# A change to a kernel

A Trainium2 kernel in raw Bass. Each change is traced through the code before it is run; then its result is given, and at the end why.

## The inputs

The reference program's inputs, by name, type and shape:

~~~text
L0_attn_x: float32 [1, 2048, 128]
L0_attn_W_q: float32 [128, 1024]
L0_attn_W_k: float32 [128, 1024]
L0_attn_W_v: float32 [128, 1024]
L0_attn_W_o: float32 [1024, 128]
L0_ffn_router_w: float32 [8, 128]
L0_ffn_expert_bias: float32 [8]
L0_ffn_w1: float32 [8, 256, 128]
L0_ffn_w3: float32 [8, 256, 128]
L0_ffn_w2: float32 [8, 128, 256]
L0_ffn_sw1: float32 [2, 256, 128]
L0_ffn_sw3: float32 [2, 256, 128]
L0_ffn_sw2: float32 [2, 128, 256]
L1_attn_A_log: float32 [128, 16]
L1_attn_W_delta: float32 [128, 128]
L1_attn_W_B: float32 [128, 16]
L1_attn_W_C: float32 [128, 16]
L1_attn_ln_gamma: float32 [128]
L1_attn_ln_beta: float32 [128]
L1_attn_W_ctx: float32 [128, 128]
L1_attn_context_scale: float32 []
L1_attn_W_imp: float32 [128, 128]
L1_ffn_Wr: float32 [128, 8]
L1_ffn_W1: float32 [8, 128, 512]
L1_ffn_b1: float32 [8, 512]
L1_ffn_W2: float32 [8, 512, 128]
L1_ffn_b2: float32 [8, 128]
~~~

## The kernel

This version passes the check below. Parts that the changes do not touch are left out, as marked.

~~~python
from contextlib import ExitStack
import concourse.bass as bass
from concourse import mybir
P = 128
D = 128
T = 2048
NT = T // P
GT = 4
G = GT * P
NG = NT // GT
H, DK = 16, 64
NP = H // 2
E0, NSH, HID = 8, 2, 256
NS = 16
LAG = 3
RS = 4
E1, FF = 8, 512
NF = FF // P
EPS = 1e-5
EULER = 2.718281828459045
ARENA = 20480
F32 = mybir.dt.float32
BF16 = mybir.dt.bfloat16
F32R = mybir.dt.float32r
U32 = mybir.dt.uint32
ALU = mybir.AluOpType
ACT = mybir.ActivationFunctionType
AX = mybir.AxisListType
STAGE1 = ("q0", "q1", "k0", "k1", "v0", "v1", "kt0", "kt1", "a0", "a1", "a2", "a3")
JOBS = ("w0", "w1", "q0", "q1", "b0", "b1", "b2", "b3", "k0", "k1", "wt0", "wt1",
        "v0", "v1", "o0", "o1", "kt0", "kt1", "a0", "a1", "a2", "a3", "y")
RING = 6
def bank_of(job):
    return JOBS.index(job) % RING
def use_of(slot, job, last=NT):
    b = bank_of(job)
    mine = [j for j in JOBS if bank_of(j) == b]
    first = [j for j in mine if j in STAGE1]
    if isinstance(slot, int) and slot == 0:
        return first.index(job) + 1
    if isinstance(slot, int) and slot == last:
        mine_last = [j for j in mine if j not in STAGE1]
        return len(first) + (last - 1) * len(mine) + mine_last.index(job) + 1
    return (slot - 1) * len(mine) + (len(first) + mine.index(job) + 1)
class Steps:
    def __init__(self, eng, sem, base=0):
        self.eng, self.sem, self.base, self.n = eng, sem, base, 0
    def mark(self, ins):
        ins.then_inc(self.sem, 1)
        self.n += 1
    def wait(self):
        self.eng.wait_ge(self.sem, self.base + self.n)
def sandwich(nc, a, out):
    with ExitStack() as ctx:
        def sb(name, shape, dt=F32):
            return ctx.enter_context(nc.sbuf_tensor(name, shape, dt))
        def sem(name):
            return ctx.enter_context(nc.semaphore(name))
        bank = [ctx.enter_context(nc.psum_tensor(f"bank{i}", [P, G], F32)) for i in range(8)]
# ... lines 60 to 67 left out
        xn = sb("xn", [P, NT, D])
        xT = sb("xT", [P, T])
        n_stats = sb("n_stats", [P, NT, 6])
        n_mv = sb("n_mv", [P, NT, 2])
# ... lines 72 to 75 left out
        r_var = sb("r_var", [P, GT])
        r_rstd = sb("r_rstd", [P, GT])
        r_val = sb("r_val", [P, GT, D])
        r_new = sb("r_new", [P, GT, D])
        m_stats = sb("m_stats", [P, GT, 6])
        m_mv = sb("m_mv", [P, GT, 2])
        m_var = sb("m_var", [P, GT])
        m_rstd = sb("m_rstd", [P, GT])
        Wq = sb("Wq", [P, H * DK])
        Wk = sb("Wk", [P, H * DK])
        Wv = sb("Wv", [P, H * DK])
        Wo = sb("Wo", [P, NP, D])
        w1T = sb("w1T", [P, E0 + NSH, HID])
        w3T = sb("w3T", [P, E0 + NSH, HID])
        w2T = sb("w2T", [P, E0 + NSH, 2, D])
        routerT = sb("routerT", [P, E0])
        bias = sb("bias", [P, NT, E0])
        logit = sb("logit", [P, NT, E0])
        hit = sb("hit", [P, NT, E0])
        pick = sb("pick", [P, 2, NT, E0])
        top = sb("top", [P, 2, NT])
        place = sb("place", [P, 2, NT])
        gate = sb("gate", [P, 4, NT])
        combine = sb("combine", [P, NT, E0])
        W_delta = sb("W_delta", [P, D])
# ... lines 101 to 128 left out
        arena = attention_only.enter_context(nc.sbuf_tensor("arena", [P, ARENA], F32))
        at = [0]
        def part(n):
            at[0] += n
            assert at[0] <= ARENA
            return arena[:, at[0] - n:at[0]]
        xt = [part(P) for _ in range(2)]
        q_pad = [part(NP * 2 * P).rearrange("p (n r t) -> p n r t", n=NP, r=2) for _ in range(2)]
        v_tok = [part(H * DK) for _ in range(2)]
        k_T = part(NP * P)
        k_tok = part(H * DK)
# ... lines 140 to 148 left out
        def mx(name, shape, dt=F32):
            return mixture_only.enter_context(nc.sbuf_tensor(name, shape, dt))
# ... lines 151 to 181 left out
        ident_in, mask_in = sem("ident_in"), sem("mask_in")
        wq_in, wk_in, wv_in = sem("wq_in"), sem("wk_in"), sem("wv_in")
        wo_in = sem("wo_in")
        moe_in = sem("moe_in")
        ssm_in = sem("ssm_in")
        wr_in = sem("wr_in")
        const_set = sem("const_set")
        n_step = sem("n_step")
        n_var_ready = sem("n_var_ready")
        n_rstd_ready = sem("n_rstd_ready")
        xn_ready = sem("xn_ready")
        xT_filled = sem("xT_filled")
        xT_ready = sem("xT_ready")
        filled = [sem(f"filled{b}") for b in range(RING)]
        drained = [sem(f"drained{b}") for b in range(RING)]
        xt_ready = sem("xt_ready")
        pad_zeroed = sem("pad_zeroed")
        S_updated, S_copied = sem("S_updated"), sem("S_copied")
        C_updated, C_copied = sem("C_updated"), sem("C_copied")
        y_step = sem("y_step")
        r_var_ready = sem("r_var_ready")
        r_rstd_ready = sem("r_rstd_ready")
        m_var_ready = sem("m_var_ready")
        m_rstd_ready = sem("m_rstd_ready")
        xn_row_ready = sem("xn_row_ready")
        logit_filled = sem("logit_filled")
        w_hi_ready, w_split_ready = sem("w_hi_ready"), sem("w_split_ready")
        x_split_step, x_split_ready = sem("x_split_step"), sem("x_split_ready")
        route_step = sem("route_step")
# ... lines 211 to 274 left out
        def _(sp):
            def load_x(g):
                sp.dma_start(x[:, GT * g:GT * g + GT, :], x_dram[:, GT * g:GT * g + GT, :]).then_inc(x_in[g], 16)
            load_x(0)
            sp.dma_start(ident[:], a["ident"]).then_inc(ident_in, 16)
            sp.dma_start(Wq[:], a["W_q"]).then_inc(wq_in, 16)
            sp.dma_start(Wk[:], a["W_k"]).then_inc(wk_in, 16)
            sp.dma_start(Wv[:], a["W_v"]).then_inc(wv_in, 16)
            sp.dma_start(mask[:], a["mask"]).then_inc(mask_in, 16)
            for g in range(1, NG):
# ... lines 285 to 308 left out
            for k in range(2):
                sp.dma_start(b2s[0:1, k * D:(k + 1) * D], a["b2"][bass.ds(e[k], 1), :]).then_inc(b2_in, 16)
            for k in range(2):
                sp.dma_start(w1s[:, k, :], a["W1"][bass.ds(e[k], 1)].rearrange("a p f -> p (a f)")).then_inc(w1_in[k], 16)
                sp.dma_start(b1s[:, k, :], a["b1"][bass.ds(e[k], 1)].rearrange("a p f -> p (a f)")).then_inc(b1_in, 16)
            for k in range(2):
                sp.dma_start(w2s[:, k, :], a["W2"][bass.ds(e[k], 1)].rearrange("a p f -> p (a f)")).then_inc(w2_in[k], 16)
            for g in range(NG):
                sp.wait_ge(x_final, g + 1)
# ... lines 318 to 320 left out
        def _(pool):
# ... lines 322 to 333 left out
            for g in range(NG):
                t = slice(GT * g, GT * g + GT)
                pool.wait_ge(n_var_ready, g + 1)
                pool.tensor_tensor(n_rstd[:, t], n_var[:, t], neg_half[:, 0:GT], ALU.pow).then_inc(n_rstd_ready, 1)
            def result_rstd(n, cols):
                pool.wait_ge(r_var_ready, n + 1)
                pool.tensor_tensor(r_rstd[:, 0:cols], r_var[:, 0:cols], neg_half[:, 0:cols],
                                   ALU.pow).then_inc(r_rstd_ready, 1)
            def next_rstd(n, cols):
                pool.wait_ge(m_var_ready, n + 1)
                pool.tensor_tensor(m_rstd[:, 0:cols], m_var[:, 0:cols], neg_half[:, 0:cols],
                                   ALU.pow).then_inc(m_rstd_ready, 1)
# ... lines 346 to 348 left out
            def lower_part(e):
                pool.wait_ge(w_hi_ready, e + 1)
                for full, hi, lo in ((w1T, w1_hi, w1_lo), (w3T, w3_hi, w3_lo)):
                    ins = pool.tensor_tensor(lo[:, e, :], full[:, e, :], hi[:, e, :].bitcast(F32), ALU.subtract)
                ins.then_inc(w_split_ready, 1)
# ... lines 354 to 365 left out
            def state_group(g):
                for n in range(NS):
                    step = g * NS + n
                    pool.wait_ge(scan_done, step + 1)
                    pool.tensor_tensor(state[:, n:n + 1], hs[:, n % RS, G - 1:G], ones[:, 0:1],
                                       ALU.mult).then_inc(state_saved, 1)
                    pool.wait_ge(C_copied_out, step + 1)
                    if not (isinstance(step, int) and step < RS):
                        pool.wait_ge(yacc_done, step - (RS - 1))
                    pool.tensor_tensor(hc[:, n % RS, :], hs[:, n % RS, :], c_sb[:, n % RS, :],
                                       ALU.mult).then_inc(hc_done, 1)
# ... lines 377 to 390 left out
            pool.tensor_tensor(dif[:, 1:2], euler[0:1, 0:1], dif[:, 0:1], ALU.pow).then_inc(dexp_ready, 1)
            with pool.Fori(0, NG) as g:
                result_rstd(g + (NT + 2 * NG), GT)
        @block.tensor
        def _(pe):
            def input_transposes(layer, groups, after=None):
                for g in groups:
                    n = NG * layer + g
                    if layer == 0:
                        pe.wait_ge(xn_ready, g + 1)
                    else:
                        pe.wait_ge(xn_row_ready, GT * (g + 1))
                    if n >= 2:
                        pe.wait_ge(xT_ready, n - 1)
                    for k in range(GT):
                        last = pe.transpose(bank[6 + g % 2][:, k * P:(k + 1) * P], xn[:, GT * g + k, :], ident[:])
                    last.then_inc(xT_filled, 1)
                    if after and g:
                        after(g - 1)
                if after:
# ... lines 411 to 413 left out
            def attention_slot(s, odd, first=False, last=False, inter=True):
                now, old = odd, 1 - odd
                def bank_free(job):
                    n = use_of(s, job)
                    if not (isinstance(n, int) and n == 1):
                        pe.wait_ge(drained[bank_of(job)], n - 1)
                def copied(slot, job):
                    pe.wait_ge(drained[bank_of(job)], use_of(slot, job))
                def done(job, ins):
                    ins.then_inc(filled[bank_of(job)], 1)
                def w_job(w):
                    job = f"w{w}"
                    bank_free(job)
                    if w == 0:
                        copied(s - 1, "a1")
                        copied(s - 1, "kt0")
                        copied(s - 1, "kt1")
                    else:
                        copied(s - 1, "a2")
                        copied(s - 1, "a3")
                    if inter:
                        pe.wait_ge(S_copied, s - 1)
                    b = bank[bank_of(job)]
                    for i in range(4):
                        p = 4 * w + i
                        for r in range(2):
                            h = 2 * p + r
                            ins = pe.matmul(b[DK * r:DK * r + DK, i * P:(i + 1) * P], k_tok[:, h * DK:(h + 1) * DK],
                                            a_T[:, h * P:(h + 1) * P], start=(i == 0), stop=not inter,
                                            skip_group_check=True)
                    if inter:
                        for i in range(4):
                            p = 4 * w + i
                            ins = pe.matmul(b[:, i * P:(i + 1) * P], S_sb[:, p, :], q_T[old][:, p * P:(p + 1) * P],
                                            start=False, stop=True, skip_group_check=True)
                    done(job, ins)
                def state_update(target, keys, values, sem_done):
                    for p in range(NP):
                        for r in range(2):
                            h = 2 * p + r
                            ins = pe.matmul(target[DK * r:DK * r + DK, p * DK:(p + 1) * DK],
                                            keys[:, h * DK:(h + 1) * DK], values[:, h * DK:(h + 1) * DK],
                                            start=(not inter and p == 0), stop=True, skip_group_check=True)
                    ins.then_inc(sem_done, 1)
                def projection(job, w_sb):
                    bank_free(job)
                    for i in range(4):
                        p = 4 * int(job[-1]) + i
                        ins = pe.matmul(bank[bank_of(job)][:, i * P:(i + 1) * P], w_sb[:, p * P:(p + 1) * P],
                                        xt[now], start=True, stop=True)
                    done(job, ins)
                def scores(job, keys, queries):
                    for i in range(2):
                        p = 2 * int(job[-1]) + i
                        ins = pe.matmul(bank[bank_of(job)][:, i * 2 * P:(i + 1) * 2 * P], keys[:, p * P:(p + 1) * P],
                                        queries[:, p, :, :].rearrange("p r t -> p (r t)"), start=True, stop=True)
                    done(job, ins)
                def turn(job, src):
                    for i in range(4):
                        p = 4 * int(job[-1]) + i
                        ins = pe.transpose(bank[bank_of(job)][:, i * P:(i + 1) * P], src[:, p * P:(p + 1) * P], ident[:])
                    done(job, ins)
                if not first:
                    w_job(0)
                    w_job(1)
                    if not last:
                        if not inter:
                            pe.wait_ge(xT_ready, NG)
                        state_update(bank[6], k_tok, k_tok, S_updated)
                if not last:
                    pe.wait_ge(xt_ready, s + 1)
                    if first:
                        pe.wait_ge(wq_in, 16)
                    projection("q0", Wq)
                    projection("q1", Wq)
                if not first:
                    for n in range(4):
                        bank_free(f"b{n}")
                        if n < 3:
                            copied(s, f"w{n // 2}")
                        scores(f"b{n}", w_T, q_pad[old])
                if not last:
                    if first:
                        pe.wait_ge(wk_in, 16)
                    projection("k0", Wk)
                    projection("k1", Wk)
                if not first:
                    bank_free("wt0")
                    turn("wt0", w_T)
                    bank_free("wt1")
                    turn("wt1", w_T)
                if not last:
                    if first:
                        pe.wait_ge(wv_in, 16)
                    for n in range(2):
                        bank_free(f"v{n}")
                        done(f"v{n}", pe.matmul(bank[bank_of(f"v{n}")][:], xt[now], Wv[:, n * G:(n + 1) * G],
                                                start=True, stop=True))
                if not first:
                    for n in range(2):
                        job = f"o{n}"
                        bank_free(job)
                        copied(s, f"b{2 * n}")
                        copied(s, f"b{2 * n + 1}")
                        if n == 0:
                            copied(s - 1, "v0")
                            copied(s - 1, "v1")
                        if inter:
                            pe.wait_ge(C_copied, s - 1)
                        b = bank[bank_of(job)]
                        for i in range(4):
                            p = 4 * n + i
                            for r in range(2):
                                h = 2 * p + r
                                ins = pe.matmul(b[DK * r:DK * r + DK, i * P:(i + 1) * P],
                                                v_tok[old][:, h * DK:(h + 1) * DK], b_T[:, h * P:(h + 1) * P],
                                                start=(i == 0), stop=not inter, skip_group_check=True)
                        if inter:
                            for i in range(4):
                                p = 4 * n + i
                                ins = pe.matmul(b[:, i * P:(i + 1) * P], C_sb[:, p, :],
                                                q_T[old][:, p * P:(p + 1) * P], start=False, stop=True,
                                                skip_group_check=True)
                        done(job, ins)
                    if not last:
                        copied(s, "wt0")
                        copied(s, "wt1")
                        state_update(bank[7], w_tok, v_tok[old], C_updated)
                if not last:
                    bank_free("kt0")
                    copied(s, "k0")
                    turn("kt0", k_T)
                    bank_free("kt1")
                    copied(s, "k1")
                    turn("kt1", k_T)
                    for n in range(4):
                        bank_free(f"a{n}")
                        if n % 2 == 0:
                            copied(s, f"q{n // 2}")
                        scores(f"a{n}", k_T, q_pad[now])
                if not first:
                    bank_free("y")
                    copied(s, "o0")
                    copied(s, "o1")
                    if not inter:
                        pe.wait_ge(wo_in, 16)
                    for p in range(NP):
                        ins = pe.matmul(bank[bank_of("y")][:, 0:D], o_T[:, p * P:(p + 1) * P], Wo[:, p, :],
                                        start=(p == 0), stop=(p == NP - 1))
                    done("y", ins)
            attention_slot(0, 0, first=True)
            input_transposes(0, range(1, NG))
            attention_slot(1, 1, inter=False)
            with pe.Fori(0, (NT - 2) // 2) as i:
                for u in range(2):
                    attention_slot(i * 2 + (2 + u), u)
            attention_slot(NT, 0, last=True)
            def logits(g):
                pe.wait_ge(xT_ready, NG + g + 1)
                for t in range(GT * g, GT * g + GT):
                    ins = pe.matmul(bank[5][:, t * E0:(t + 1) * E0], xT[:, t * P:(t + 1) * P], routerT[:],
                                    start=True, stop=True)
                ins.then_inc(logit_filled, 1)
            pe.wait_ge(moe_in, 16 * 9)
            input_transposes(1, range(NG), logits)
            def expert_out(g, e):
                j = min(e, E0)
                b = bank[4 + j % 2]
                pe.wait_ge(hid_ready, g * 20 + (2 * e + 2))
                if isinstance(g, int) and g == 0 and e == 1:
                    pe.wait_ge(route_step, 1)
                if e <= E0 and not (isinstance(g, int) and g == 0 and j < 2):
                    pe.wait_ge(acc_done, g * (E0 + 1) + (j if j == 0 else j - 1))
                for k in range(GT):
                    for m in range(2):
# ... lines 589 to 592 left out
            def next_transposes(n):
                pe.wait_ge(xn_ready, n + (1 - NG))
                for k in range(GT):
                    ins = pe.transpose(bank[6][:, k * P:(k + 1) * P], xn[:, k, :], ident[:])
                ins.then_inc(xT_filled, 1)
# ... lines 598 to 629 left out
            for g in range(NG):
                pe.wait_ge(xT_ready, 2 * NG + g + 1 if g < 2 else 3 * NG)
                pe.matmul(bank[g][0:96, :], W_BC3[:], xT[:, g * G:(g + 1) * G], start=True, stop=True)
                pe.matmul(bank[4 + g][:], W_delta[:], xT[:, g * G:(g + 1) * G], start=True,
                          stop=True).then_inc(zbc_filled, 1)
            def y_sum(g, n):
                pe.wait_ge(hc_done, g * NS + (n + 1))
                if n == 0 and not isinstance(g, int):
                    pe.wait_ge(yT_ready, g)
                pe.matmul(bank[5][:], ident[:], hc[:, n % RS, :], start=(n == 0), stop=(n == NS - 1),
                          skip_group_check=True).then_inc(yacc_done, 1)
# ... lines 641 to 664 left out
            def tail_in(g):
                pe.wait_ge(yT_ready, g + 1)
                if g >= 2:
                    pe.wait_ge(yn_ready, g - 1)
                for k in range(GT):
                    ins = pe.transpose(bank[g % 2][:, k * P:(k + 1) * P], y_T[:, g * G + k * P:g * G + (k + 1) * P],
                                       ident[:])
                ins.then_inc(ytok_filled, 1)
            tail_in(0)
            tail_in(1)
            for i in range(NG + 2):
# ... lines 676 to 685 left out
                if i >= 2:
                    o = i - 2
                    pe.wait_ge(xn_ready, 2 * NG + o + 1)
                    if o >= 2:
                        pe.wait_ge(xT_ready, 3 * NG + o - 1)
                    for k in range(GT):
                        ins = pe.transpose(bank[4 + o % 2][:, k * P:(k + 1) * P], xn[:, GT * o + k, :], ident[:])
# ... lines 693 to 710 left out
                def out_part(v):
                    pe.wait_ge(w2w_ready, v // NF + 1)
                    pe.wait_ge(gelu_done, g * (2 * NF) + (v + 4) + 1)
                    if v == 0:
                        pe.wait_ge(fv_ready, g + 1)
                    for k in range(GT):
                        ins = pe.matmul(bank[4][:, k * P:(k + 1) * P], hg[v][:, k * P:(k + 1) * P], w2w[:, v, :],
                                        start=(v == 0 and k == 0), stop=(v == 2 * NF - 1), skip_group_check=True)
                    ins.then_inc(yv_done, 1)
# ... lines 720 to 733 left out
        def _(act):
            def input_copies(layer, groups):
                for g in groups:
                    act.wait_ge(xT_filled, NG * layer + g + 1)
                    act.activation(xT[:, g * G:(g + 1) * G], bank[6 + g % 2][:], ACT.Copy).then_inc(xT_ready, 1)
            input_copies(0, [0])
            def tile_input(s, odd):
                act.wait_ge(xT_ready, 1 if isinstance(s, int) and s < GT else NG)
                act.activation(xt[odd], xT[:, s * P:(s + 1) * P] if isinstance(s, int) else xT[:, bass.ds(s * P, P)],
                               ACT.Copy).then_inc(xt_ready, 1)
            def attention_slot(s, odd, first=False, last=False):
                now = odd
                def copy(job, dst):
                    act.wait_ge(filled[bank_of(job)], use_of(s, job))
                    act.activation(dst, bank[bank_of(job)][:], ACT.Copy).then_inc(drained[bank_of(job)], 1)
                def copy_padded(job):
                    act.wait_ge(filled[bank_of(job)], use_of(s, job))
                    p = slice(4 * int(job[-1]), 4 * int(job[-1]) + 4)
                    act.activation(q_T[now][:, p.start * P:p.stop * P], bank[bank_of(job)][:], ACT.Copy)
                    for r in range(2):
                        half = slice(DK * r, DK * r + DK)
                        ins = act.activation(q_pad[now][half, p, r, :],
                                             bank[bank_of(job)][half, :].rearrange("p (n t) -> p n t", n=4), ACT.Copy)
                    ins.then_inc(drained[bank_of(job)], 1)
                if not first:
                    copy("w0", w_T[:, 0:G])
                    copy("w1", w_T[:, G:2 * G])
                if not last:
                    copy_padded("q0")
                    copy_padded("q1")
                    copy("k0", k_T[:, 0:G])
                    copy("k1", k_T[:, G:2 * G])
                if not first:
                    copy("wt0", w_tok[:, 0:G])
                    copy("wt1", w_tok[:, G:2 * G])
                if not last:
                    copy("v0", v_tok[now][:, 0:G])
                    copy("v1", v_tok[now][:, G:2 * G])
                    if not (isinstance(s, int) and s == NT - 1):
                        tile_input(s + 1, 1 - odd)
                if not first:
                    copy("o0", o_T[:, 0:G])
                    copy("o1", o_T[:, G:2 * G])
                if not last:
                    copy("kt0", k_tok[:, 0:G])
                    copy("kt1", k_tok[:, G:2 * G])
            act.wait_ge(pad_zeroed, 2)
            tile_input(0, 0)
            attention_slot(0, 0, first=True)
            input_copies(0, range(1, NG))
            attention_slot(1, 1)
            with act.Fori(0, (NT - 2) // 2 - 1) as i:
                for u in range(2):
                    attention_slot(i * 2 + (2 + u), u)
            attention_slot(NT - 2, 0)
            attention_slot(NT - 1, 1)
            attention_slot(NT, 0, last=True)
            input_copies(1, range(NG))
            def next_copy(g):
                act.wait_ge(xT_filled, g + (2 * NG + 1))
                act.activation(wait_slot[:], neg_half[:, 0:1], ACT.Copy)
                dst = xT[:, g * G:(g + 1) * G] if isinstance(g, int) else xT[:, bass.ds(g * G, G)]
                act.activation(dst, bank[6][:], ACT.Copy).then_inc(xT_ready, 1)
            def expert_group(g):
                for e in range(E0 + NSH):
                    for m in range(2):
                        act.wait_ge(ab_filled, g * 20 + (2 * e + m + 1))
                        if not (isinstance(g, int) and e == 0):
                            act.wait_ge(hid_ready, g * 20 + (2 * e + m - 1))
                        act.activation(sil[:, m, :], bank[2 * m][:], ACT.Silu).then_inc(sil_ready, 1)
                    if e == 8 and not isinstance(g, int):
                        next_copy(g - 1)
            expert_group(0)
            with act.Fori(1, NG) as g:
                expert_group(g)
            next_copy(NG - 1)
# ... lines 810 to 823 left out
            def y_copy(g):
                act.wait_ge(yacc_done, g * NS + NS)
                act.activation(wait_slot[:], neg_half[:, 0:1], ACT.Copy)
                dst = y_T[:, g * G:(g + 1) * G] if isinstance(g, int) else y_T[:, bass.ds(g * G, G)]
                act.activation(dst, bank[5][:], ACT.Copy).then_inc(yT_ready, 1)
            act.wait_ge(delta_ready, NG)
            def state_group(g):
                first = isinstance(g, int)
                for n in range(NS):
                    step = g * NS + n
                    if n == 0:
                        if not first:
                            act.wait_ge(decay_ready, g * NS)
                            act.activation(wait_slot[:], neg_half[:, 0:1], ACT.Copy)
                        act.activation(delta_g, delta[:, bass.ds(g * G, G)], ACT.Copy).then_inc(delta_copied, 1)
                        act.wait_ge(delta_copied, g + 1)
                    act.wait_ge(C_filled, step + 1)
# ... lines 841 to 853 left out
            def normed(dst, src, scale, bias):
                for k in range(GT):
                    ins = act.activation(dst(k), src(k), ACT.Identity, scale=scale[:, k:k + 1], bias=bias[:, k:k + 1])
                return ins
            for i in range(NG + 3):
# ... lines 859 to 881 left out
                if i >= 3:
                    o = i - 3
                    act.wait_ge(xT_filled, 3 * NG + o + 1)
                    act.activation(xT[:, o * G:(o + 1) * G], bank[4 + o % 2][:], ACT.Copy,
                                   accum_out=pool_part[:, o:o + 1]).then_inc(xT_ready, 1)
            act.wait_ge(b1_in, 32)
            with act.Fori(0, NG) as g:
                for v in range(2 * NF):
                    act.wait_ge(hf_filled, g * (2 * NF) + (v + 1))
                    act.wait_ge(yv_done, g * (2 * NF) + v + 1)
                    act.activation(hg[v], bank[v % 4][:], ACT.Gelu,
                                   bias=b1s[:, v // NF, v % NF:v % NF + 1]).then_inc(gelu_done, 1)
        @block.vector
        def _(dve):
            n_steps = Steps(dve, n_step)
            def normalise(g):
                dve.wait_ge(n_rstd_ready, g + 1)
                for k in range(GT):
                    t = GT * g + k
                    ins = dve.tensor_scalar(xn[:, t, :], x[:, t, :], n_mv[:, t, 0:1], n_rstd[:, t:t + 1],
                                            ALU.subtract, ALU.mult)
                ins.then_inc(xn_ready, 1)
            for g in range(NG):
                dve.wait_ge(x_in[g], 16)
                for k in range(GT):
                    ins = dve.bn_stats(n_stats[:, GT * g + k, :], x[:, GT * g + k, :])
                n_steps.mark(ins)
                n_steps.wait()
                for k in range(GT):
                    ins = dve.bn_aggr(n_mv[:, GT * g + k, :], n_stats[:, GT * g + k, :])
                n_steps.mark(ins)
                n_steps.wait()
                dve.tensor_scalar(n_var[:, GT * g:GT * g + GT], n_mv[:, GT * g:GT * g + GT, 1],
                                  EPS, None, ALU.add).then_inc(n_var_ready, 1)
                if g != 1:
                    normalise(max(g - 1, 0))
            normalise(NG - 1)
            def row_stats(steps, srcs, stats, mv, var, var_ready):
                k_all = len(srcs)
                for k, src in enumerate(srcs):
                    ins = dve.bn_stats(stats[:, k, :], src)
                steps.mark(ins)
                steps.wait()
                dve.memset(var[:, 0:k_all], 0.0)
                for k in range(k_all):
                    ins = dve.bn_aggr(mv[:, k, :], stats[:, k, :])
                steps.mark(ins)
                steps.wait()
                dve.tensor_scalar(var[:, 0:k_all], mv[:, 0:k_all, 1], EPS, None, ALU.add).then_inc(var_ready, 1)
            def scaled(dsts, srcs, mv, rstd):
                for k, (dst, src) in enumerate(zip(dsts, srcs)):
                    ins = dve.tensor_scalar(dst, src, mv[:, k, 0:1], rstd[:, k:k + 1], ALU.subtract, ALU.mult)
                return ins
            def result_stats(steps, srcs):
                row_stats(steps, srcs, r_stats, r_mv, r_var, r_var_ready)
            def next_stats(steps, cols):
                row_stats(steps, [r_new[:, k, :] for k in range(cols)], m_stats, m_mv, m_var, m_var_ready)
            dve.wait_ge(mask_in, 16)
            dve.wait_ge(pad_zeroed, 4)
            def attention_slot(s, first=False, last=False):
                def masked(job, dst):
                    dve.wait_ge(filled[bank_of(job)], use_of(s, job))
                    dve.tensor_tensor(dst, bank[bank_of(job)][:], mask[:], ALU.mult)\
                       .then_inc(drained[bank_of(job)], 1)
                def state_copy(dst, src):
                    for r in range(2):
                        half = slice(DK * r, DK * r + DK)
                        ins = dve.tensor_copy(dst[half, :, half], src[half, :].rearrange("p (n c) -> p n c", n=NP))
                    return ins
                if not first and not last:
                    dve.wait_ge(S_updated, s)
                    state_copy(S_sb, bank[6]).then_inc(S_copied, 1)
                if not first:
                    for n in range(4):
                        masked(f"b{n}", b_T[:, n * G:(n + 1) * G])
                    if not last:
                        dve.wait_ge(C_updated, s)
                        state_copy(C_sb, bank[7]).then_inc(C_copied, 1)
                if not last:
                    for n in range(4):
                        masked(f"a{n}", a_T[:, n * G:(n + 1) * G])
                if not first:
                    y = bank[bank_of("y")][:, 0:D]
                    dve.wait_ge(filled[bank_of("y")], use_of(s, "y"))
                    steps = Steps(dve, y_step, (s - 1) * 5)
                    result_stats(steps, [y])
                    dve.wait_ge(r_rstd_ready, s)
                    dve.tensor_scalar(r_val[:, 0, :], y, r_mv[:, 0, 0:1], r_rstd[:, 0:1], ALU.subtract, ALU.mult)\
                       .then_inc(drained[bank_of("y")], 1)
                    dve.wait_ge(drained[bank_of("y")], use_of(s, "y"))
                    row = x[:, s - 1, :] if isinstance(s, int) else x[:, bass.ds(s - 1, 1), :].rearrange("p a d -> p (a d)")
                    steps.mark(dve.tensor_tensor(r_new[:, 0, :], row, r_val[:, 0, :], ALU.add))
                    steps.wait()
                    dve.tensor_scalar(row, r_new[:, 0, :], 1.0, None, ALU.mult)
                    next_stats(steps, 1)
                    dve.wait_ge(m_rstd_ready, s)
                    row_n = xn[:, s - 1, :] if isinstance(s, int) else xn[:, bass.ds(s - 1, 1), :].rearrange("p a d -> p (a d)")
                    scaled([row_n], [r_new[:, 0, :]], m_mv, m_rstd).then_inc(xn_row_ready, 1)
                    assert steps.n == 5, steps.n
            attention_slot(0, first=True)
            attention_slot(1)
            with dve.Fori(2, NT) as s:
                attention_slot(s)
            attention_slot(NT, last=True)
            dve.wait_ge(xn_row_ready, NT)
            dve.wait_ge(moe_in, 16 * 9)
            def upper_parts(e):
                for hi, full in ((w1_hi, w1T), (w3_hi, w3T)):
                    ins = dve.tensor_copy(hi[:, e, :], full[:, e, :])
                ins.then_inc(w_hi_ready, 1)
            def split_x(g):
                cols = slice(g * G, (g + 1) * G)
                x_steps.mark(dve.tensor_copy(xT_hi[:, cols], xT[:, cols]))
                x_steps.wait()
                dve.tensor_tensor(xT_lo[:, cols], xT[:, cols], xT_hi[:, cols].bitcast(F32), ALU.subtract)\
                   .then_inc(x_split_ready, 1)
            x_steps = Steps(dve, x_split_step)
            dve.wait_ge(xT_ready, 2 * NG)
            route = Steps(dve, route_step)
            def step(ins):
                route.mark(ins)
                route.wait()
            def wide(v):
                return v.unsqueeze(2).to_broadcast([P, NT, E0])
            def route_choice(c):
# ... lines 1007 to 1015 left out
                if c == 0:
                    step(dve.scalar_tensor_tensor(out=logit[:], in0=pick[:, 0], scalar=-3e38, in1=logit[:],
                                                  op0=ALU.mult, op1=ALU.add))
                else:
                    dve.tensor_tensor(gate[:, 0, :], top[:, 1, :], top[:, 0, :], ALU.subtract).then_inc(gate_dif, 1)
            def route_weights():
                dve.wait_ge(gate_exp, 1)
                step(dve.tensor_scalar(gate[:, 2, :], gate[:, 1, :], 1.0, None, ALU.add))
                step(dve.reciprocal(gate[:, 2, :], gate[:, 2, :]))
                step(dve.tensor_tensor(gate[:, 3, :], gate[:, 1, :], gate[:, 2, :], ALU.mult))
                step(dve.tensor_tensor(pick[:, 0], pick[:, 0], wide(gate[:, 2, :]), ALU.mult))
                step(dve.tensor_tensor(pick[:, 1], pick[:, 1], wide(gate[:, 3, :]), ALU.mult))
                step(dve.tensor_tensor(combine[:], pick[:, 0], pick[:, 1], ALU.add))
            def new_rows(steps, g, srcs, n_result):
                rows = x[:, g * GT:(g + 1) * GT, :] if isinstance(g, int) else x[:, bass.ds(g * GT, GT), :]
                dve.wait_ge(r_rstd_ready, n_result)
                steps.mark(scaled([r_val[:, k, :] for k in range(GT)], srcs, r_mv, r_rstd))
                steps.wait()
                steps.mark(dve.tensor_tensor(r_new[:], rows, r_val[:], ALU.add))
                steps.wait()
                return dve.tensor_scalar(rows, r_new[:], 1.0, None, ALU.mult)
            moe_rows = [moe_out[:, k, :] for k in range(GT)]
# ... lines 1038 to 1054 left out
            def next_xn(g):
                dve.wait_ge(m_rstd_ready, g + (NT + 1))
                if not isinstance(g, int):
                    dve.wait_ge(xT_filled, g + 2 * NG)
                scaled([xn[:, k, :] for k in range(GT)], [r_new[:, k, :] for k in range(GT)], m_mv, m_rstd)\
                    .then_inc(xn_ready, 1)
# ... lines 1061 to 1111 left out
            for g in range(NG):
                cols = slice(g * G, (g + 1) * G)
                dve.wait_ge(zbc_filled, g + 1)
                head.mark(dve.tensor_copy(bc[:, cols], bank[g][0:96, :]))
                head.wait()
                head.mark(dve.tensor_tensor(bc_rest, bank[g][0:96, :], bc[:, cols], ALU.subtract))
                head.wait()
                head.mark(dve.tensor_copy(bc_mid[:], bc_rest))
                head.wait()
                dve.tensor_copy(bc[32:64, cols], bc_mid[32:64, :])
                dve.tensor_tensor(bc[64:96, cols], bc_rest[64:96, :], bc_mid[64:96, :],
                                  ALU.subtract).then_inc(bc_ready, 1)
            for g in range(NG):
                cols = slice(g * G, (g + 1) * G)
# ... lines 1126 to 1131 left out
                def drive_n(n):
                    if n == 0:
                        dve.wait_ge(dx_ready, g + 1)
                    dve.wait_ge(B_filled, g * NS + (n + 1))
                    if not (first and n < RS):
                        dve.wait_ge(scan_done, g * NS + n - (RS - 1))
                    dve.tensor_tensor(drive[:, n % RS, :], dx[:, bass.ds(g * G, G)], bank[B_bank[n % RS]][:],
                                      ALU.mult).then_inc(drive_done, 1)
# ... lines 1140 to 1155 left out
            def ctx_rows(g):
                return [ctx_v[:, g % 2, k * P:(k + 1) * P] for k in range(GT)]
            def y_rows(g):
                return [bank[g % 2][:, k * P:(k + 1) * P] for k in range(GT)]
            def bias_of(out, mv, rstd):
                return dve.scalar_tensor_tensor(out=out, in0=mv[:, :, 0], scalar=-1.0, in1=rstd,
                                                op0=ALU.mult, op1=ALU.mult)
            for i in range(NG + 2):
# ... lines 1164 to 1166 left out
                if i >= 2:
# ... lines 1168 to 1173 left out
                    tail.mark(dve.tensor_tensor(rows, rows, r_val[:], ALU.add))
                    tail.wait()
                    row_stats(tail, [rows[:, k, :] for k in range(GT)], m_stats, m_mv, m_var, m_var_ready)
                if i < NG:
# ... lines 1178 to 1182 left out
                if 1 <= i <= NG:
                    dve.wait_ge(ctx_drained, i)
                    result_stats(tail, ctx_rows(i - 1))
            dve.wait_ge(xT_ready, 4 * NG)
            pick_steps = Steps(dve, pick_step)
            def pick_do(ins):
                pick_steps.mark(ins)
                pick_steps.wait()
            pick_do(dve.tensor_reduce(pooled[:, 0:1], pool_part[:], AX.X, ALU.add))
            dve.tensor_scalar(pooled[:, 1:2], pooled[:, 0:1], 1.0 / T, None, ALU.mult).then_inc(pooled_ready, 1)
# ... lines 1193 to 1195 left out
            dve.max_index(idx8[:], top8[:], lg[:]).then_inc(idx_ready, 1)
            dve.tensor_tensor(dif[:, 0:1], top8[:, 1:2], top8[:, 0:1], ALU.subtract).then_inc(dif_ready, 1)
            dve.wait_ge(dexp_ready, 1)
            pick_do(dve.tensor_scalar(dif[:, 2:3], dif[:, 1:2], 1.0, None, ALU.add))
# ... lines 1200 to 1202 left out
            for g in range(NG):
                cols = slice(g * G, (g + 1) * G)
                xf_steps.mark(dve.tensor_copy(xT_hi[:, cols], xT[:, cols]))
                xf_steps.wait()
                dve.tensor_tensor(xT_lo[:, cols], xT[:, cols], xT_hi[:, cols].bitcast(F32), ALU.subtract)\
                   .then_inc(xf_split_ready, 1)
            w1s_steps = Steps(dve, w1s_step)
            for k in range(2):
                dve.wait_ge(w1_in[k], 16)
                w1s_steps.mark(dve.tensor_copy(w1s_hi[:, k, :], w1s[:, k, :]))
                w1s_steps.wait()
                dve.tensor_tensor(w1s_lo[:, k, :], w1s[:, k, :], w1s_hi[:, k, :].bitcast(F32), ALU.subtract)\
                   .then_inc(w1s_split_ready, 1)
# ... lines 1216 to 1228 left out
            with dve.Fori(0, NG) as g:
# ... lines 1230 to 1237 left out
                steps.mark(scaled([r_val[:, k, :] for k in range(GT)], f_rows, r_mv, r_rstd))
                steps.wait()
                rows = x[:, bass.ds(g * GT, GT), :]
                dve.tensor_tensor(rows, rows, r_val[:], ALU.add).then_inc(x_final, 1)
                dve.wait_ge(x_final, g + 1)
def kernel(**inputs):
# ... lines 1244 to 1253 left out
    arrays = {
        "x": i["L0_attn_x"].reshape(T, D),
        "ident": np.eye(P, dtype=np.float32),
        "mask": np.tile(later, (1, GT)),
# ... lines 1258 to 1277 left out
    aps = {k[:-5]: nc.dram_tensor(k, v.shape, mybir.dt.from_np(v.dtype), kind="ExternalInput").ap()
           for k, v in arrays.items()}
    out = nc.dram_tensor("out_dram", (1, T, D), F32, kind="ExternalOutput").ap()
# ... lines 1281 to 1284 left out
~~~

## The check

Each version is built for the chip and then run in the instruction-level simulator with its race detector on. The run must end, and the outputs must be finite and agree with the reference within bounds. A version can fail by a data race, a semaphore race, a deadlock, NaN or inf, wrong values, a read of memory that it has not written, or a refusal by the build. The simulator fills memory that was never written with NaN and refuses most reads of bytes that still belong to an earlier tile.

## Change 1, to the kernel above

~~~diff
--- before.py
+++ after.py
@@ -28,7 +28,7 @@
 AX = mybir.AxisListType
 STAGE1 = ("q0", "q1", "k0", "k1", "v0", "v1", "kt0", "kt1", "a0", "a1", "a2", "a3")
 JOBS = ("w0", "w1", "q0", "q1", "b0", "b1", "b2", "b3", "k0", "k1", "wt0", "wt1",
-        "v0", "v1", "o0", "o1", "kt0", "kt1", "a0", "a1", "a2", "a3", "y")
+        "v0", "v1", "kt0", "kt1", "o0", "o1", "a0", "a1", "a2", "a3", "y")
 RING = 6
 def bank_of(job):
     return JOBS.index(job) % RING
@@ -85,6 +85,8 @@
         Wk = sb("Wk", [P, H * DK])
         Wv = sb("Wv", [P, H * DK])
         Wo = sb("Wo", [P, NP, D])
+        Wk_hi, Wk_lo, Wv_hi, Wv_lo = [sb(n, [P, H * DK], F32R) for n in ("Wk_hi", "Wk_lo", "Wv_hi", "Wv_lo")]
+        xt_hi, xt_lo = sb("xt_hi", [P, P], F32R), sb("xt_lo", [P, P], F32R)
         w1T = sb("w1T", [P, E0 + NSH, HID])
         w3T = sb("w3T", [P, E0 + NSH, HID])
         w2T = sb("w2T", [P, E0 + NSH, 2, D])
@@ -195,6 +197,8 @@
         filled = [sem(f"filled{b}") for b in range(RING)]
         drained = [sem(f"drained{b}") for b in range(RING)]
         xt_ready = sem("xt_ready")
+        kv_step, Wk_split_ready, Wv_split_ready = sem("kv_step"), sem("Wk_split_ready"), sem("Wv_split_ready")
+        xt_step, xt_split_ready = sem("xt_step"), sem("xt_split_ready")
         pad_zeroed = sem("pad_zeroed")
         S_updated, S_copied = sem("S_updated"), sem("S_copied")
         C_updated, C_copied = sem("C_updated"), sem("C_copied")
@@ -426,8 +430,8 @@
                     bank_free(job)
                     if w == 0:
                         copied(s - 1, "a1")
-                        copied(s - 1, "kt0")
-                        copied(s - 1, "kt1")
+                        copied(s - 1, "k0")
+                        copied(s - 1, "k1")
                     else:
                         copied(s - 1, "a2")
                         copied(s - 1, "a3")
@@ -462,6 +466,13 @@
                         ins = pe.matmul(bank[bank_of(job)][:, i * P:(i + 1) * P], w_sb[:, p * P:(p + 1) * P],
                                         xt[now], start=True, stop=True)
                     done(job, ins)
+                def wide_projection(job, w_hi, w_lo):
+                    bank_free(job)
+                    b = bank[bank_of(job)]
+                    cols = slice(G * int(job[-1]), G * int(job[-1]) + G)
+                    pe.matmul(b[:], xt_hi[:], w_hi[:, cols], start=True, stop=False)
+                    pe.matmul(b[:], xt_hi[:], w_lo[:, cols], start=False, stop=False)
+                    done(job, pe.matmul(b[:], xt_lo[:], w_hi[:, cols], start=False, stop=True))
                 def scores(job, keys, queries):
                     for i in range(2):
                         p = 2 * int(job[-1]) + i
@@ -493,10 +504,11 @@
                             copied(s, f"w{n // 2}")
                         scores(f"b{n}", w_T, q_pad[old])
                 if not last:
+                    pe.wait_ge(xt_split_ready, s + 1)
                     if first:
-                        pe.wait_ge(wk_in, 16)
-                    projection("k0", Wk)
-                    projection("k1", Wk)
+                        pe.wait_ge(Wk_split_ready, 1)
+                    wide_projection("k0", Wk_hi, Wk_lo)
+                    wide_projection("k1", Wk_hi, Wk_lo)
                 if not first:
                     bank_free("wt0")
                     turn("wt0", w_T)
@@ -504,11 +516,13 @@
                     turn("wt1", w_T)
                 if not last:
                     if first:
-                        pe.wait_ge(wv_in, 16)
-                    for n in range(2):
-                        bank_free(f"v{n}")
-                        done(f"v{n}", pe.matmul(bank[bank_of(f"v{n}")][:], xt[now], Wv[:, n * G:(n + 1) * G],
-                                                start=True, stop=True))
+                        pe.wait_ge(Wv_split_ready, 1)
+                    wide_projection("v0", Wv_hi, Wv_lo)
+                    wide_projection("v1", Wv_hi, Wv_lo)
+                    bank_free("kt0")
+                    turn("kt0", k_tok)
+                    bank_free("kt1")
+                    turn("kt1", k_tok)
                 if not first:
                     for n in range(2):
                         job = f"o{n}"
@@ -540,16 +554,10 @@
                         copied(s, "wt1")
                         state_update(bank[7], w_tok, v_tok[old], C_updated)
                 if not last:
-                    bank_free("kt0")
-                    copied(s, "k0")
-                    turn("kt0", k_T)
-                    bank_free("kt1")
-                    copied(s, "k1")
-                    turn("kt1", k_T)
                     for n in range(4):
                         bank_free(f"a{n}")
                         if n % 2 == 0:
-                            copied(s, f"q{n // 2}")
+                            copied(s, f"kt{n // 2}")
                         scores(f"a{n}", k_T, q_pad[now])
                 if not first:
                     bank_free("y")
@@ -761,8 +769,8 @@
                 if not last:
                     copy_padded("q0")
                     copy_padded("q1")
-                    copy("k0", k_T[:, 0:G])
-                    copy("k1", k_T[:, G:2 * G])
+                    copy("k0", k_tok[:, 0:G])
+                    copy("k1", k_tok[:, G:2 * G])
                 if not first:
                     copy("wt0", w_tok[:, 0:G])
                     copy("wt1", w_tok[:, G:2 * G])
@@ -771,12 +779,11 @@
                     copy("v1", v_tok[now][:, G:2 * G])
                     if not (isinstance(s, int) and s == NT - 1):
                         tile_input(s + 1, 1 - odd)
+                    copy("kt0", k_T[:, 0:G])
+                    copy("kt1", k_T[:, G:2 * G])
                 if not first:
                     copy("o0", o_T[:, 0:G])
                     copy("o1", o_T[:, G:2 * G])
-                if not last:
-                    copy("kt0", k_tok[:, 0:G])
-                    copy("kt1", k_tok[:, G:2 * G])
             act.wait_ge(pad_zeroed, 2)
             tile_input(0, 0)
             attention_slot(0, 0, first=True)
@@ -901,6 +908,16 @@
                     ins = dve.tensor_scalar(xn[:, t, :], x[:, t, :], n_mv[:, t, 0:1], n_rstd[:, t:t + 1],
                                             ALU.subtract, ALU.mult)
                 ins.then_inc(xn_ready, 1)
+            def weight_split(w, hi, lo, done):
+                kv_steps.mark(dve.tensor_copy(hi[:], w[:]))
+                kv_steps.wait()
+                dve.tensor_tensor(lo[:], w[:], hi[:].bitcast(F32), ALU.subtract).then_inc(done, 1)
+            def tile_split(t):
+                cols = xT[:, t * P:(t + 1) * P] if isinstance(t, int) else xT[:, bass.ds(t * P, P)]
+                dve.tensor_copy(xt_hi[:], cols).then_inc(xt_step, 1)
+                dve.wait_ge(xt_step, t + 1)
+                dve.tensor_tensor(xt_lo[:], cols, xt_hi[:].bitcast(F32), ALU.subtract).then_inc(xt_split_ready, 1)
+            kv_steps = Steps(dve, kv_step)
             for g in range(NG):
                 dve.wait_ge(x_in[g], 16)
                 for k in range(GT):
@@ -915,6 +932,13 @@
                                   EPS, None, ALU.add).then_inc(n_var_ready, 1)
                 if g != 1:
                     normalise(max(g - 1, 0))
+                if g == 0:
+                    dve.wait_ge(wk_in, 16)
+                    weight_split(Wk, Wk_hi, Wk_lo, Wk_split_ready)
+                    dve.wait_ge(xT_ready, 1)
+                    tile_split(0)
+                    dve.wait_ge(wv_in, 16)
+                    weight_split(Wv, Wv_hi, Wv_lo, Wv_split_ready)
             normalise(NG - 1)
             def row_stats(steps, srcs, stats, mv, var, var_ready):
                 k_all = len(srcs)
@@ -957,6 +981,10 @@
                     if not last:
                         dve.wait_ge(C_updated, s)
                         state_copy(C_sb, bank[7]).then_inc(C_copied, 1)
+                if not last and not (isinstance(s, int) and s == NT - 1):
+                    if first:
+                        dve.wait_ge(filled[bank_of("v1")], use_of(0, "v1"))
+                    tile_split(s + 1)
                 if not last:
                     for n in range(4):
                         masked(f"a{n}", a_T[:, n * G:(n + 1) * G])
@@ -980,8 +1008,9 @@
                     assert steps.n == 5, steps.n
             attention_slot(0, first=True)
             attention_slot(1)
-            with dve.Fori(2, NT) as s:
+            with dve.Fori(2, NT - 1) as s:
                 attention_slot(s)
+            attention_slot(NT - 1)
             attention_slot(NT, last=True)
             dve.wait_ge(xn_row_ready, NT)
             dve.wait_ge(moe_in, 16 * 9)
~~~

### Trace

1. The diff in order.
 - `JOBS`: kt0, kt1 move ahead of o0, o1, so kt0/kt1 go from banks 4/5 to 2/3 and o0/o1 from 2/3 to 4/5.
 - SBUF: `Wk_hi, Wk_lo, Wv_hi, Wv_lo` [128,1024] and `xt_hi, xt_lo` [128,128], all F32R. Five semaphores: `kv_step`, two weight-split, `xt_step`, `xt_split_ready`.
 - PE: `w_job` waits on k0/k1. `wide_projection` makes k and v token-major from three matmuls. kt turns `k_tok`, before o. Scores a wait on kt in place of q.
 - ACT: k goes to `k_tok`, kt to `k_T`, and kt is copied before o.
 - DVE: `weight_split`, `tile_split`, their calls in group 0 and in each slot; the Fori ends at NT-1 and slot 15 is peeled.

2. Bank counts. New lists:
 - bank 0: w0, b2, v0, a0; bank 1: w1, b3, v1, a1.
 - bank 2: q0, k0, kt0, a2; bank 3: q1, k1, kt1, a3.
 - bank 4: b0, wt0, o0, y; bank 5: b1, wt1, o1.

 PE issues w, q, b, k, wt, v, kt, o, a, y, the list order in every bank. Slot 0: bank 2 uses 1 to 4, bank 0 uses 1 and 2, banks 4 and 5 none. Slot 1: b0 is use 0+0+0+1 = 1, so `bank_free` skips its wait; q0 is (1-1)*4+4+0+1 = 5 and waits for 4, a2 of slot 0. Slot 16: bank 4 has y at 15*4+4 = 64, o1 in bank 5 at 15*3+3 = 48. Counts agree. ACT and DVE both increment a `drained`, but each fill waits for the previous drain, so increments are serial.

3. Does any other code meet o in its new bank? `logits` writes bank 5 after slot 16, where o1 is now read by ACT. The y job has `copied(s, "o1")` before its matmuls, so the drain precedes `logits` on PE. Bank 4 still ends with y. Banks 2 and 3 end at a2/a3 of slot 15, waited by w1 in slot 16.

4. Does kt read `k_tok` before ACT has written it? The `copied(s, "k0")` lines are gone. kt0 follows k0 in bank 2, so `bank_free("kt0")` waits for exactly k0's drain: slot 0, value 2; slot 1, 4+2 = 6. kt1 does so in bank 3. Columns 0:512 and 512:1024 match p = 0..3 and 4..7.

5. Shape of the result: `xt_hi[:]` is stationary with features on partitions, so the product is tokens by 512 columns, the layout `k_tok` needs. Transposed per pair it is [pair dims, tokens], the old `k_T`. The v layout was already this.

6. Is `k_tok` overwritten too early, now that k0 is copied mid-slot? Slot s reads the old `k_tok` in w0, w1 and `state_update(bank[6], ...)`, all ahead of k0 on PE. ACT waits for k0's fill. The Trainium skill's tensor page says matmuls start and complete in program order, so those reads are over. Next slot's w jobs wait `copied(s - 1, "k0")` and "k1". `k_T` is rewritten after the kt turns, behind the earlier a scores on PE.

7. With `copied(s, "q..")` removed, can scores read `q_pad` early? a0/a1 use pairs 0..3, a2/a3 pairs 4..7. `bank_free("k0")` and `bank_free("k1")` had to see q0 and q1 drained, and that increment sits on the last of the three ACT copies, on a queue the PSUM page of the Trainium skill calls strict FIFO. PE is past both. The kt waits cover `k_T` by the same halves.

8. `xt_hi`/`xt_lo` are single buffers. Can `tile_split(s + 1)` overwrite them while k and v of slot s still read? Slot 0: DVE waits `filled[1]` at 1, the v1 product; k0, k1 and v0 precede it on PE. Slot 1, slot 8, slot 14: DVE has waited `C_updated` at s, and PE issues that update after v1. Slot 15 is an int and skips the split; slot 16 is last. Calls give tiles 0, 1, 2, 3..15: 16 increments, and PE's largest wait is 16. The pair inside is closed by `dve.wait_ge(xt_step, t + 1)`, one increment per tile. That matters, since the Vector page says the drain does not make a same-engine read-after-write safe.

9. Does DVE read `xT` before it is filled? Tiles 0 to 3 are in group 0, covered by `dve.wait_ge(xT_ready, 1)`. Tile 4 is split in slot 3 with no direct wait. PE in slot 1 runs `pe.wait_ge(xT_ready, NG)` before the S update, and DVE in slot 1 waits `S_updated` at 1; the chain orders all four copies before it. The opposite hazard, layer 1 overwriting `xT`: PE issues those transposes after slot 15, where it waited for `xt_split_ready` 16, and ACT waits for them.

10. Start-up cycle? DVE in g = 0 runs `normalise(0)`, then waits `wk_in`, issued unconditionally by SP, then `xT_ready` 1. ACT's `input_copies(0, [0])` precedes all its other printed waits. The PE call for group 0 falls in left-out lines 411 to 413; `input_transposes` waits `xn_ready` 1, which DVE has already given. PE then needs the Wk split, tile 0 and the Wv split, all made in g = 0 without a wait on the attention slots.

11. Steady cycle? In slot s PE runs kt before o; ACT copies wt, v, kt, o in the same order. o0 needs wt0 drained and b masked, then C. DVE after C splits tile s+1, then masks a, then takes y. Slot s+1 asks for `xt_split_ready` s+2, which depends only on C of slot s. ACT's `tile_input` waits on `xT_ready`, already NG from slot 1 on. No circle.

12. Operands: DVE converts F32 to F32R and writes lo from `hi[:].bitcast(F32)`, SBUF only. Each matmul has K = 128 and 512 fp32 outputs, one bank; the first has start, the next two accumulate, nothing else enters that bank between. Dropping lo times lo leaves a far smaller error than one F32R pass. The Trainium skill does not give F32R's width.

13. Space grows by 4*4096 + 2*512 = 17408 bytes per partition. Arena 81920 plus printed weights, x, xn and xT leave clear room in the attention phase, but lines 101 to 128 and 151 to 181 are left out, so the total cannot be formed. The full semaphore count is equally unseen.

14. Weighing: no read lacks its writer and no wait lacks its increment. The riskiest new access is `tile_split(s + 1)` on the single `xt_hi`, closed by `dve.wait_ge(C_updated, s)` and, in slot 0, by the wait on `filled` for v1. The remaining doubt is unseen space. The forecast is that it passes.

Verdict before the run: it passes the check (chance of passing: 84 in 100).

### Result

The version passed the check.

## Why change 1 passed

A near version failed with a data race:

~~~text
RaceCondition: Single-core race (core 0)
WRITE(xt_hi) without proper synchronization with prior op READ(xt_hi) which is PE instruction #23, but this WRITE is only synchronized with PE instructions through #4.
Prior Instruction I-507 :  PE Matmult out=[dt.float32@bank1_set:[[512, 128], [1, 512]]] in=[dt.float32r@Wv_lo_set+512:[[1024, 128], [1, 512]], dt.float32r@xt_hi_set:[[128, 128], [1, 128]]] start_tensor_calc=False stop_tensor_calc=False tile_size=(128, 128) tile_position=(0, 0) 
Current Instruction I-3354 : DVE TensorCopy wait:S[pad_zeroed]>=4 out=[dt.float32r@xt_hi_set:[[128, 128], [1, 128]]] in=[dt.float32@xT_set+128:[[2048, 128], [1, 128]]]  update:S[xt_step]++1
~~~

From that version to this one:

~~~diff
--- before.py
+++ after.py
@@ -521,8 +521,6 @@
                     wide_projection("v1", Wv_hi, Wv_lo)
                     bank_free("kt0")
-                    copied(s, "k0")
                     turn("kt0", k_tok)
                     bank_free("kt1")
-                    copied(s, "k1")
                     turn("kt1", k_tok)
                 if not first:
@@ -560,5 +558,4 @@
                         bank_free(f"a{n}")
                         if n % 2 == 0:
-                            copied(s, f"q{n // 2}")
                             copied(s, f"kt{n // 2}")
                         scores(f"a{n}", k_T, q_pad[now])
@@ -986,4 +983,6 @@
                         state_copy(C_sb, bank[7]).then_inc(C_copied, 1)
                 if not last and not (isinstance(s, int) and s == NT - 1):
+                    if first:
+                        dve.wait_ge(filled[bank_of("v1")], use_of(0, "v1"))
                     tile_split(s + 1)
                 if not last:
~~~

The place most likely to break is the single buffer `xt_hi`/`xt_lo`. In slot 0 PE reads it for k0, k1, v0 and v1, while DVE overwrites it with tile 1. Slot 0 has no `C_updated` wait, because that wait is under `if not first`. The line that keeps it right is `dve.wait_ge(filled[bank_of("v1")], use_of(0, "v1"))`: bank 1, value 1. v1 is the last job of slot 0 to read the buffer, and the skill's tensor page says matmuls complete in program order, so one wait covers k0, k1 and v0 too.

The near version lacks that wait, and its message names the pair. PE #23 reads `xt_hi_set` with `Wv_lo_set+512` into bank 1, which is v1's second matmul. The unordered write is the DVE copy from `xT_set+128`, `tile_split(1)`, with only `pad_zeroed>=4` on it and PE ordered through #4.

In slots 1 to 14 `dve.wait_ge(C_updated, s)` does the same work, since PE issues that update after v1. Slot 15 makes no split.

The deciding rule is in the message: a write must be ordered after the earlier reads of the same bytes. Which schedule would corrupt data on a chip is not run.

The trace in hindsight. The forecast was right. Step 8 decided it: it asked about the single buffer and closed slot 0 by the v1 wait and later slots by `C_updated`. The near version's message confirms the slot 0 half; the later slots rest on the code and on the pass. Step 11 is false in one phrase: "depends only on C of slot s". DVE reaches `tile_split(s + 1)` after `S_updated`, four b fills and then `C_updated`, and in slot 0 after v1's fill. PE issues the S update and the b scores before that C update, so no circle follows. Step 10 rests on left-out lines for the group 0 transposes and step 13 for the space total; the pass settles both for the build and the simulator.

To carry over. When a change adds a single-buffered operand that one engine rewrites per slot, check that the first slot has its own wait on the last reader, since the steady-state wait may be skipped there.
